# Gated cross-attention and ternary-weight feed-forward layer over eight batches

A Trainium2 kernel in raw Bass, and a series of changes to it. Each change is traced through the code, then its result is given.

Batches run as a software pipeline: step n computes keys and queries for batch n+2, score maxima and values for n+1, attention for n, and the two feed-forward halves for n-1 and n-2. Steps -2 to 1 and 6 to 9 are unrolled, and a loop runs steps 2 to 5 two at a time. The tensor engine writes its side products into two alternating banks `ps_m`, numbered by `Step.names`: `take` waits on `free` until the earlier use of a bank is evicted, and `given` waits on `full` until the matmuls are done. The scalar engine does exponentials and copies, the vector engine statistics and evictions, gpsimd residues and rounding, and the sync queue the DMAs. Counting semaphores order all of it.

## The inputs

The reference program's inputs, by name, type and shape:

~~~text
x: float32 [8, 100, 256]
ctx_1024: float32 [8, 361, 256]
g_xattn: float32 [1]
g_ffn: float32 [1]
L0_xattn_wq_w: float32 [256, 256]
L0_xattn_wk_w: float32 [256, 256]
L0_xattn_wv_w: float32 [256, 256]
L0_xattn_dense_w: float32 [256, 256]
L0_xattn_wq_b: float32 [256]
L0_xattn_wk_b: float32 [256]
L0_xattn_wv_b: float32 [256]
L0_xattn_dense_b: float32 [256]
L0_ffn_w1: float32 [1024, 256]
L0_ffn_b1: float32 [1024]
L0_ffn_w2: float32 [256, 1024]
L0_ffn_b2: float32 [256]
~~~

## The kernel

This version passes the check below.

~~~python
from contextlib import ExitStack
import numpy as np
import concourse.bass as bass
from concourse import mybir
F32 = mybir.dt.float32
BF16 = mybir.dt.bfloat16
I32 = mybir.dt.int32
ALU = mybir.AluOpType
ACT = mybir.ActivationFunctionType
AX_X = mybir.AxisListType.X
NB, LQ, D = 8, 100, 256
LK, NH, DH = 361, 16, 16
F = 1024
P = 128
CH = D // P
FCH = F // P
KEYS = [121, 120, 120]
KOFF = [0, 121, 241]
NC = len(KEYS)
G = 4
UNITS = (NH // G) * NC
KQ = LK + LQ
EPS = 1e-5
SCALE = DH ** -0.5
TWO_ONES = float(np.array([0x3F803F80], np.uint32).view(np.float32)[0])
ROUND = 1.5 * 2.0 ** 23
QMAX = 127.0
TERMS = [(0, 0), (0, 1), (0, 2), (1, 0), (1, 1), (2, 0)]
TR = len(TERMS) * DH
STACKS = sum(1 if k == q else 2 for k, q in TERMS)
MR = 2
class Batch:
    def __init__(self, pair, odd):
        self.pair, self.odd = pair, odd
        self.n = 2 * pair + odd
    def plus(self, d):
        return Batch(self.pair + (self.odd + d) // 2, (self.odd + d) % 2)
def head_of(s):
    return (s % 2) * (NH // 2) + s // 2
def build(nc, x, ctxT, wT, w1T, w2T, cols, rows, out):
    ctx = ExitStack()
    with ctx:
        def sb(name, shape, dt=F32):
            return ctx.enter_context(nc.sbuf_tensor(name, shape, dt))
        def pb(name, shape, dt=F32):
            return ctx.enter_context(nc.psum_tensor(name, shape, dt))
        def sem(name):
            return ctx.enter_context(nc.semaphore(name))
        def pair(name):
            return [sem(f"{name}{n}") for n in range(2)]
        x_sb = sb("x_sb", [LQ, NB, D])
        xb = sb("xb", [LQ, NB, D])
        x1 = sb("x1", [LQ, 2, D])
        ctx_sb = sb("ctx_sb", [P, 2, CH, LK])
        w_sb = sb("w_sb", [P, 4, CH, D])
        w1_sb = sb("w1_sb", [P, CH, F])
        w2_sb = sb("w2_sb", [P, FCH, D])
        w1q = sb("w1q", [P, CH, F], BF16)
        w2q = sb("w2q", [P, FCH, D], BF16)
        col_sb = sb("col_sb", [P, 2, CH])
        row_sb = sb("row_sb", [P, 3 * D + F + 2])
        bv = row_sb[:, 0:D]
        bd = row_sb[:, D:2 * D]
        b2 = row_sb[:, 2 * D:3 * D]
        b1 = row_sb[:, 3 * D:3 * D + F]
        gates = row_sb[:, 3 * D + F:3 * D + F + 2]
        tg = sb("tg", [P, 2])
        bdg = sb("bdg", [P, D])
        b2g = sb("b2g", [P, D])
        ident = sb("ident", [P, P])
        identb = sb("identb", [P, P], BF16)
        ones = sb("ones", [P, P])
        bst = sb("bst", [LQ, NB, 6])
        mv = sb("mv", [LQ, NB, 2])
        ve = sb("ve", [LQ, NB])
        rstd = sb("rstd", [LQ, NB])
        nt = sb("nt", [LQ, 3, NB])
        xn = sb("xn", [LQ, D])
        xnT = sb("xnT", [P, CH, LQ])
        kqf = sb("kqf", [P, CH, KQ])
        res = sb("res", [P, CH, KQ])
        parts = sb("parts", [P, 3, CH, KQ], BF16)
        stk_flat = sb("stk", [TR + MR, 2 * NH * KQ], BF16)
        stk = stk_flat[:, :].rearrange("r (o h k) -> r o h k", o=2, h=NH)
        mx = sb("mx", [LQ, NH])
        nm = sb("nm", [LQ, MR, NH], BF16)
        nmT = sb("nmT", [MR * NH, LQ], BF16)
        va = sb("va", [KEYS[0], 2, NC, NH, 32])
        pr = sb("pr", [KEYS[0], 3, G * LQ])
        raw = sb("raw", [P, NH // G, LQ])
        rden = sb("rden", [LQ, NH])
        cn = sb("cn", [LQ, D])
        cnT = sb("cnT", [P, CH, LQ])
        wsum = sb("wsum", [P, 2])
        wmean = sb("wmean", [P, 2])
        wscale = sb("wscale", [P, 2])
        wdeq = sb("wdeq", [P, 2])
        wjunk = sb("wjunk", [P, CH * F])
        wt = sb("wt", [P, 2, CH * F])
        bstf = sb("bstf", [LQ, 6])
        mvf = sb("mvf", [LQ, 2])
        big = sb("big", [LQ, 2])
        vin = sb("vin", [LQ, 2])
        rs = sb("rs", [LQ, 2])
        ntf = sb("ntf", [LQ, 2, 2])
        am = sb("am", [LQ, 2])
        inv = sb("inv", [LQ, 2])
        fq = sb("fq", [LQ, 2])
        dq = sb("dq", [LQ, 2])
        ss = sb("ss", [LQ, 1])
        xc = sb("xc", [LQ, D])
        xq = sb("xq", [LQ, D])
        q1 = sb("q1", [LQ, D], BF16)
        q1T = sb("q1T", [P, CH, LQ], BF16)
        hb = sb("hb", [LQ, F])
        hg = sb("hg", [LQ, F])
        junk = sb("junk", [LQ, F])
        hq = sb("hq", [LQ, F])
        q2 = sb("q2", [LQ, F], BF16)
        q2T = sb("q2T", [P, FCH, LQ], BF16)
        xb2 = sb("xb2", [LQ, 2, D])
        yo = sb("yo", [LQ, 2, D])
        ps_t = pb("ps_t", [P, 3, 512])
        ps_s = pb("ps_s", [P, 2, 512])
        ps_o = pb("ps_o", [P, 512])
        ps_m = [pb(f"ps_m{n}", [P, 512]) for n in range(2)]
        s_x = sem("s_x")
        s_w = sem("s_w")
        s_col = sem("s_col")
        s_row = sem("s_row")
        s_w1 = sem("s_w1")
        s_w2 = sem("s_w2")
        ctx_loaded = pair("ctx_loaded")
        consts = sem("consts")
        passed = sem("passed")
        x_stats = sem("x_stats")
        w_bounded = sem("w_bounded")
        xb2_ready = sem("xb2_ready")
        v_made = sem("v_made")
        ident_made = sem("ident_made")
        tanh_done = sem("tanh_done")
        bias_gated = sem("bias_gated")
        xb_done = sem("xb_done")
        dve = sem("dve")
        pool = sem("pool")
        act_own = sem("act_own")
        xn_ready = sem("xn_ready")
        xnT_ready = sem("xnT_ready")
        kv_done = sem("kv_done")
        kq_out = sem("kq_out")
        p0_done = sem("p0_done")
        r1_done = sem("r1_done")
        p1_done = sem("p1_done")
        p2_done = sem("p2_done")
        stacked = pair("stacked")
        max_loaded = pair("max_loaded")
        v_ready = sem("v_ready")
        s_full = sem("s_full")
        s_read = sem("s_read")
        nm_ready = sem("nm_ready")
        t_full = sem("t_full")
        exp_done = sem("exp_done")
        pv_done = sem("pv_done")
        raw_done = sem("raw_done")
        cn_ready = sem("cn_ready")
        cnT_ready = sem("cnT_ready")
        full = pair("full")
        free = pair("free")
        w_abs = sem("w_abs")
        w_sum = sem("w_sum")
        w_scaled = sem("w_scaled")
        w_ternary = sem("w_ternary")
        mean_ready = sem("mean_ready")
        factors = sem("factors")
        q1_ready = sem("q1_ready")
        g_done = sem("g_done")
        sq_done = sem("sq_done")
        hq_ready = sem("hq_ready")
        q2_ready = sem("q2_ready")
        y_ready = sem("y_ready")
        out_done = pair("out_done")
        K0_AT, XT_AT, K1_AT, Q_AT = 1, 2, 3, 4
        P0_AT, P1_AT, STEPS_AT, Q1T_AT = 5, 8, 9, 10
        class Step:
            def __init__(self, b, base=0, more=0):
                n = b.n if isinstance(b.n, int) else None
                self.b = b
                self.kqv = n is None or n + 2 < NB
                self.maxs = n is None or -1 <= n < NB - 1
                self.attn = n is None or 0 <= n < NB
                self.up = n is None or 0 <= n - 1 < NB
                self.down = n is None or 0 <= n - 2 < NB
                kqv, up, down, maxs, attn = self.kqv, self.up, self.down, self.maxs, self.attn
                self.names = [name for name, there in [
                    ("K0", kqv), ("xT", kqv), ("K1", kqv), ("Q", kqv), ("q1T", up), ("mT", maxs), ("h0", up), ("h1", up),
                    ("rawT", attn), ("V01", maxs), ("cnT", attn), ("q2T", down), ("V2", maxs),
                    ("dense", attn), ("y", down)] if there]
                self.base, self.more = base, more
            def bank(self, name):
                return (self.base + self.names.index(name)) % 2
            def before(self, name):
                return (self.base + self.names.index(name)) // 2 + self.more
        starts, at = {}, 0
        for b in range(-2, NB + 2):
            starts[b] = at
            at += len(Step(Batch(b // 2, b % 2)).names)
        PAIRS = range(1, NB // 2 - 1)
        PER = starts[2 * PAIRS[0] + 2] - starts[2 * PAIRS[0]]
        assert PER % 2 == 0 and all(starts[2 * p + 2] - starts[2 * p] == PER for p in PAIRS)
        def number_of(n):
            return Step(Batch(n // 2, n % 2), starts[n])
        def steps(eng, one, own=None, links=0):
            for n in range(-2, 2 * PAIRS[0]):
                one(number_of(n))
            with eng.Fori(PAIRS[0], PAIRS[-1] + 1) as i:
                if own:
                    own[1][0] = (i - PAIRS[0]) * links
                    before = own[0][0]
                for odd in range(2):
                    one(Step(Batch(i, odd), starts[2 * PAIRS[0] + odd] - PER * PAIRS[0], PER // 2 * i))
                assert not own or own[0][0] - before == links, own[0][0] - before
            if own:
                own[1][0] = links * (len(PAIRS) - 1)
            for n in range(2 * (PAIRS[-1] + 1), NB + 2):
                one(number_of(n))
        def wait(eng, s, value):
            if not (isinstance(value, int) and value <= 0):
                eng.wait_ge(s, value)
        def take(eng, st, name):
            wait(eng, free[st.bank(name)], st.before(name))
            return ps_m[st.bank(name)]
        def given(eng, st, name):
            eng.wait_ge(full[st.bank(name)], st.before(name) + 1)
            return ps_m[st.bank(name)]
        block = ctx.enter_context(nc.Block())
        @block.sync
        def _(sp):
            sp.dma_start(w_sb[:, :, :, :], wT).then_inc(s_w, 16)
            sp.dma_start(ctx_sb[:, 0], ctxT[0]).then_inc(ctx_loaded[0], 16)
            sp.dma_start(x_sb[:, :, :], x.rearrange("b q d -> q b d")).then_inc(s_x, 16)
            sp.dma_start(col_sb[:, :, :], cols).then_inc(s_col, 16)
            sp.dma_start(row_sb[:, :], rows.partition_broadcast(P)).then_inc(s_row, 16)
            sp.dma_start(ctx_sb[:, 1], ctxT[1]).then_inc(ctx_loaded[1], 16)
            sp.dma_start(w1_sb[:, :, :], w1T).then_inc(s_w1, 16)
            sp.dma_start(w2_sb[:, :, :], w2T).then_inc(s_w2, 16)
            def stack(b, part, count):
                sp.wait_ge((p0_done, p1_done, p2_done)[part], count)
                for t, (kp, qp) in enumerate(TERMS):
                    to = stk[t * DH:(t + 1) * DH, b.odd]
                    if kp == qp == part:
                        sp.dma_start(to, parts[:, part, :, :]).then_inc(stacked[b.odd], 16)
                    elif kp == part:
                        sp.dma_start(to[:, :, 0:LK], parts[:, part, :, 0:LK]).then_inc(stacked[b.odd], 16)
                    elif qp == part:
                        sp.dma_start(to[:, :, LK:KQ], parts[:, part, :, LK:KQ]).then_inc(stacked[b.odd], 16)
            def maxima(b, st):
                sp.wait_ge(free[st.bank("mT")], st.before("mT") + 1)
                sp.dma_start(stk[TR:TR + MR, b.odd, :, LK:KQ], nmT[:, :]).then_inc(max_loaded[b.odd], 16)
            def step(st):
                b = st.b
                made = b.n + 3
                if st.attn and st.kqv:
                    sp.wait_ge(v_made, b.n + 1)
                    sp.sem_inc(passed, 1)
                    sp.dma_start(ctx_sb[:, b.odd], ctxT[bass.ds(b.n + 2, 1)].rearrange("o p c k -> p (o c) k")
                                 ).then_inc(ctx_loaded[b.odd], 16)
                if st.kqv:
                    if not (isinstance(b.n, int) and b.n < 0):
                        sp.wait_ge(t_full, UNITS * (b.n + 1))
                        sp.sem_inc(passed, 1)
                    stack(b.plus(2), 0, made)
                if st.maxs:
                    maxima(b.plus(1), st)
                if st.kqv:
                    stack(b.plus(2), 1, made)
                    stack(b.plus(2), 2, made)
                if st.down:
                    sp.wait_ge(y_ready, b.n - 1)
                    sp.dma_start(out[bass.ds(b.n - 2, 1)].rearrange("o q d -> (o q) d"), yo[:, b.odd]
                                 ).then_inc(out_done[b.odd], 16)
            steps(sp, step)
            for odd in range(2):
                sp.wait_ge(out_done[odd], 16 * (NB // 2))
        @block.gpsimd
        def _(gp):
            n, turns = [0], [0]
            def reach(s, value):
                gp.wait_ge(s, value)
                if not isinstance(value, int):
                    gp.sem_inc(passed, 1)
            def link(ins):
                n[0] += 1
                ins.then_inc(pool, 1)
                reach(pool, n[0] + turns[0])
            link(nc.gpsimd.memset(ident[:, :], 0.0))
            link(nc.gpsimd.affine_select(out=ident[:, :], in_=ident[:, :], compare_op=ALU.not_equal, fill=1.0,
                                         base=0, pattern=[[-1, P]], channel_multiplier=1))
            nc.gpsimd.tensor_copy(identb[:, :], ident[:, :]).then_inc(ident_made, 1)
            nc.gpsimd.memset(ones[:, :], 1.0).then_inc(ident_made, 1)
            gp.wait_ge(ident_made, 2)
            nc.gpsimd.memset(stk_flat[TR:TR + MR, :].bitcast(F32), TWO_ONES).then_inc(consts, 1)
            gp.wait_ge(consts, 1)
            nc.gpsimd.memset(va[:, :, :, :, DH:32], 1.0).then_inc(consts, 1)
            gp.wait_ge(consts, 2)
            def residue(b, part):
                if part == 1:
                    gp.wait_ge(p0_done, b.n + 1)
                    nc.gpsimd.tensor_tensor(res[:, :, :], kqf[:, :, :], parts[:, 0], ALU.subtract).then_inc(r1_done, 1)
                else:
                    gp.wait_ge(p1_done, b.n + 1)
                    nc.gpsimd.tensor_tensor(parts[:, 2], res[:, :, :], parts[:, 1], ALU.subtract).then_inc(p2_done, 1)
            def ternary(k, w, wq, n, last):
                if not last:
                    gp.wait_ge(w_scaled, 1)
                    nc.gpsimd.tensor_scalar(wt[:, k], w, wscale[:, k:k + 1], ROUND, ALU.mult, ALU.add).then_inc(w_ternary, 1)
                else:
                    gp.wait_ge(w_bounded, k + 1)
                    nc.gpsimd.tensor_scalar(wq, wt[:, k], 1.0, -ROUND, ALU.mult, ALU.add).then_inc(w_ternary, 1)
            def x1_bias(b):
                reach(mean_ready, b.n + 1)
                nc.gpsimd.tensor_tensor(xb2[:, b.odd], x1[:, b.odd], b2g[0:LQ, :], ALU.add).then_inc(xb2_ready, 1)
            def up(b):
                reach(factors, b.n + 1)
                link(nc.gpsimd.tensor_scalar(xq[:, :], xc[:, :], fq[:, 0:1], ROUND, ALU.mult, ALU.add))
                nc.gpsimd.tensor_scalar(q1[:, :], xq[:, :], 1.0, -ROUND, ALU.mult, ALU.add).then_inc(q1_ready, 1)
            def down(b):
                reach(hq_ready, b.n + 1)
                nc.gpsimd.tensor_scalar(q2[:, :], hq[:, :], 1.0, -ROUND, ALU.mult, ALU.add).then_inc(q2_ready, 1)
            def step(st):
                b = st.b
                if st.up:
                    x1_bias(b.plus(-1))
                if st.kqv:
                    residue(b.plus(2), 1)
                if st.up:
                    up(b.plus(-1))
                if st.down:
                    down(b.plus(-2))
                if st.kqv:
                    residue(b.plus(2), 2)
                if isinstance(b.n, int) and b.n == -1:
                    gp.wait_ge(bias_gated, 1)
                    nc.gpsimd.tensor_tensor(xb[:, :, :], x_sb[:, :, :], bdg[0:LQ, None, :].to_broadcast([LQ, NB, D]),
                                            ALU.add).then_inc(xb_done, 1)
                if isinstance(b.n, int) and b.n in (-1, 0):
                    for k, w, wq in ((0, w1_sb, w1q), (1, w2_sb, w2q)):
                        ternary(k, w[:, :, :].rearrange("p c f -> p (c f)"), wq[:, :, :].rearrange("p c f -> p (c f)"),
                                CH * F, b.n == 0)
            steps(gp, step, (n, turns), links=2 * 1)
        @block.scalar
        def _(act):
            act.sem_inc(exp_done, 3)
            act.sem_inc(raw_done, 1)
            act.wait_ge(s_row, 16)
            nc.scalar.activation(tg[:, :], gates, ACT.Tanh).then_inc(tanh_done, 1)
            def k_evict(b, st, c):
                ps = given(act, st, f"K{c}")
                if c == 0:
                    wait(act, r1_done, b.n)
                nc.scalar.activation(kqf[:, c, 0:LK], ps[:, 0:LK], ACT.Identity,
                                     bias=col_sb[:, 0, c:c + 1]).then_inc(free[st.bank(f"K{c}")], 1)
            def q_evict(b, st):
                ps = given(act, st, "Q")
                nc.scalar.activation(kqf[:, 0, LK:KQ], ps[:, 0:LQ], ACT.Identity, bias=col_sb[:, 1, 0:1])
                nc.scalar.activation(kqf[:, 1, LK:KQ], ps[:, LQ:2 * LQ], ACT.Identity,
                                     bias=col_sb[:, 1, 1:2]).then_inc(free[st.bank("Q")], 1)
            def xT_evict(b, st):
                ps = given(act, st, "xT")
                nc.scalar.activation(xnT[:, :, :], ps[:, 0:CH * LQ].rearrange("p (c q) -> p c q", c=CH),
                                     ACT.Copy).then_inc(free[st.bank("xT")], 1)
            def part0(b, st):
                act.wait_ge(free[st.bank("Q")], st.before("Q") + 1)
                act.wait_ge(free[st.bank("K1")], st.before("K1") + 1)
                before = b.plus(-1)
                if not (isinstance(b.n, int) and b.n == 0):
                    act.wait_ge(stacked[before.odd], 16 * STACKS * (before.pair + 1))
                nc.scalar.activation(parts[:, 0], kqf[:, :, :], ACT.Copy).then_inc(p0_done, 1)
            def part1(b):
                act.wait_ge(r1_done, b.n + 1)
                nc.scalar.activation(parts[:, 1], res[:, :, :], ACT.Copy).then_inc(p1_done, 1)
            def exps(b, u):
                c = u % NC
                act.wait_ge(t_full, UNITS * b.n + u + 1)
                act.wait_ge(pv_done, UNITS * b.n + u + 1)
                nc.scalar.activation(pr[0:KEYS[c], u % 3, :], ps_t[0:KEYS[c], u % 3, 0:G * LQ], ACT.Exp,
                                     scale=SCALE).then_inc(exp_done, 1)
            def magnitudes(k, w, n):
                wait(act, w_abs, k)
                nc.scalar.activation(wjunk[:, 0:n], w, ACT.Abs, accum_out=wsum[:, k:k + 1]).then_inc(w_abs, 1)
            def q1T_evict(st):
                ps = given(act, st, "q1T").bitcast(BF16)
                nc.scalar.activation(q1T[:, :, :], ps[:, 0:CH * LQ].rearrange("p (c q) -> p c q", c=CH),
                                     ACT.Copy).then_inc(free[st.bank("q1T")], 1)
            def gelu(b, st):
                act.wait_ge(free[st.bank("h0")], st.before("h0") + 1)
                act.wait_ge(free[st.bank("h1")], st.before("h1") + 1)
                nc.scalar.activation(hg[:, :], hb[:, :], ACT.Gelu).then_inc(g_done, 1)
            def squares(b):
                act.wait_ge(g_done, b.n + 1)
                nc.scalar.activation(junk[:, :], hg[:, :], ACT.Square, accum_out=ss[:, :]).then_inc(sq_done, 1)
            def to_steps(b):
                act.wait_ge(factors, b.n + 2)
                nc.scalar.activation(hq[:, :], hg[:, :], ACT.Copy, scale=fq[:, 1:2], bias=ROUND).then_inc(hq_ready, 1)
            def q2T_evict(st):
                ps = given(act, st, "q2T").bitcast(BF16)
                nc.scalar.activation(q2T[:, :, :], ps[:, 0:FCH * LQ].rearrange("p (c q) -> p c q", c=FCH),
                                     ACT.Copy).then_inc(free[st.bank("q2T")], 1)
            def step(st):
                b = st.b
                for u in range(UNITS):
                    if st.attn:
                        exps(b, u)
                    if st.kqv and u in (K0_AT, K1_AT):
                        k_evict(b.plus(2), st, (K0_AT, K1_AT).index(u))
                    if st.kqv and u == XT_AT:
                        xT_evict(b.plus(2), st)
                    if st.kqv and u == Q_AT:
                        q_evict(b.plus(2), st)
                    if st.kqv and u == P0_AT:
                        part0(b.plus(2), st)
                    if st.kqv and u == P1_AT:
                        part1(b.plus(2))
                    if st.down and u == STEPS_AT:
                        to_steps(b.plus(-2))
                    if st.up and u == Q1T_AT:
                        q1T_evict(st)
                if st.attn:
                    act.wait_ge(pv_done, 3 + UNITS * (b.n + 1))
                    nc.scalar.activation(raw[:, :, :], ps_o[:, 0:NH // G * LQ].rearrange("p (g q) -> p g q", q=LQ),
                                         ACT.Copy).then_inc(raw_done, 1)
                if st.up:
                    gelu(b.plus(-1), st)
                if st.attn:
                    ps = given(act, st, "cnT")
                    nc.scalar.activation(cnT[:, :, :], ps[:, 0:CH * LQ].rearrange("p (c q) -> p c q", c=CH),
                                         ACT.Copy).then_inc(free[st.bank("cnT")], 1)
                if st.down:
                    q2T_evict(st)
                if st.up:
                    squares(b.plus(-1))
                if isinstance(b.n, int) and b.n == -1:
                    act.wait_ge(s_w1, 16)
                    magnitudes(0, w1_sb[:, :, :].rearrange("p c f -> p (c f)"), CH * F)
                    act.wait_ge(s_w2, 16)
                    magnitudes(1, w2_sb[:, :, :].rearrange("p c f -> p (c f)"), FCH * D)
            act.wait_ge(s_col, 16)
            steps(act, step)
        @block.vector
        def _(dv):
            n = [0]
            turns = [0]
            def link(ins, between=None):
                n[0] += 1
                ins.then_inc(dve, 1)
                if between:
                    between()
                dv.wait_ge(dve, n[0] + turns[0])
            V = nc.vector
            def rsqrt(y, v, t0, t1, between=None):
                link(V.tensor_scalar(t0.bitcast(I32), v.bitcast(I32), 1, None, ALU.logical_shift_right), between)
                link(V.tensor_scalar(y.bitcast(I32), t0.bitcast(I32), -1, 0x5F3759DF, ALU.mult, ALU.add), between)
                for _ in range(3):
                    link(V.scalar_tensor_tensor(out=t0, in0=y, scalar=-0.5, in1=v, op0=ALU.mult, op1=ALU.mult), between)
                    link(V.tensor_tensor(t1, t0, y, ALU.mult), between)
                    link(V.scalar_tensor_tensor(out=y, in0=t1, scalar=1.5, in1=y, op0=ALU.add, op1=ALU.mult), between)
            dv.wait_ge(s_x, 16)
            for b in range(NB):
                V.bn_stats(bst[:, b, :], x_sb[:, b, :]).then_inc(x_stats, 1)
            for b in range(NB):
                dv.wait_ge(x_stats, b + 1)
                last = V.bn_aggr(mv[:, b, :], bst[:, b, :])
            link(last)
            link(V.tensor_scalar(ve[:, :], mv[:, :, 1], EPS, None, ALU.add))
            rsqrt(rstd[:, :], ve[:, :], nt[:, 0, :], nt[:, 1, :])
            def norm(b):
                at_ = bass.ds(b.n, 1)
                if not (isinstance(b.n, int) and b.n == 0):
                    dv.wait_ge(p0_done, b.n)
                    dv.sem_inc(passed, 1)
                V.tensor_scalar(xn[:, :], x_sb[:, at_, :].rearrange("q o d -> q (o d)"),
                                mv[:, at_, 0], rstd[:, at_], ALU.subtract, ALU.mult).then_inc(xn_ready, 1)
            def maxes(b, lo, hi):
                for s in range(lo, hi):
                    dv.wait_ge(s_full, NH * b.n + s + 1)
                    V.reduce_max(mx[:, s:s + 1], ps_s[0:LQ, s % 2, 0:LK], AX_X).then_inc(s_read, 1)
            def minus_max(b):
                dv.wait_ge(s_read, NH * (b.n + 1))
                link(V.tensor_scalar(nm[:, 0, :], mx[:, :], -1.0, None, ALU.mult))
                V.scalar_tensor_tensor(out=nm[:, 1, :], in0=mx[:, :], scalar=-1.0, in1=nm[:, 0, :],
                                       op0=ALU.mult, op1=ALU.subtract).then_inc(nm_ready, 1)
            def mT_evict(b, st):
                ps = given(dv, st, "mT")
                before = b.plus(-1)
                if not (isinstance(b.n, int) and b.n == 0):
                    dv.wait_ge(max_loaded[before.odd], 16 * (before.pair + 1))
                V.tensor_copy(nmT[:, :], ps.bitcast(BF16)[0:MR * NH, 0:LQ]).then_inc(free[st.bank("mT")], 1)
            def values(b, st, name):
                ps = given(dv, st, name)
                chunks = (0, 1) if name == "V01" else (2,)
                if name == "V2":
                    dv.sem_inc(v_made, 1)
                if not isinstance(b.n, int) or b.n >= 2:
                    dv.wait_ge(pv_done, 3 + UNITS * (b.n - 1))
                for c in chunks:
                    last = V.tensor_tensor(
                        va[0:KEYS[c], b.odd, c, :, 0:DH],
                        ps[0:KEYS[c], (c % 2) * D:(c % 2) * D + D].rearrange("k (h d) -> k h d", d=DH),
                        bv[0:KEYS[c], :].rearrange("k (h d) -> k h d", d=DH), ALU.add)
                last.then_inc(free[st.bank(name)], 1)
            def normalize(b, st):
                ps = given(dv, st, "rawT")[0:LQ, :].rearrange("q (s e) -> q s e", e=32)
                link(V.reciprocal(rden[:, :], ps[:, :, DH]))
                V.tensor_tensor(cn[:, :].rearrange("q (s d) -> q s d", d=DH), ps[:, :, 0:DH],
                                rden[:, :, None].to_broadcast([LQ, NH, DH]), ALU.mult).then_inc(free[st.bank("rawT")], 1)
            def residual(b, st):
                ps = given(dv, st, "dense")
                V.scalar_tensor_tensor(out=x1[:, b.odd], in0=ps[0:LQ, 0:D], scalar=tg[0:LQ, 0:1],
                                       in1=xb[:, bass.ds(b.n, 1), :].rearrange("q o d -> q (o d)"),
                                       op0=ALU.mult, op1=ALU.add).then_inc(free[st.bank("dense")], 1)
                dv.wait_ge(free[st.bank("dense")], st.before("dense") + 1)
            def up_stats(b, between):
                V.bn_stats(bstf[:, :], x1[:, b.odd]).then_inc(dve, 1)
                n[0] += 1
                between()
                dv.wait_ge(dve, n[0] + turns[0])
                dv.sem_inc(passed, 1)
                V.bn_aggr(mvf[:, :], bstf[:, :]).then_inc(mean_ready, 1)
                between()
                dv.wait_ge(mean_ready, b.n + 1)
                link(V.tensor_scalar(xc[:, :], x1[:, b.odd], mvf[:, 0:1], None, ALU.subtract), between)
                V.reduce_max(big[:, 0:1], xc[:, :], AX_X, apply_absolute_value=True)
                link(V.tensor_scalar(vin[:, 0:1], mvf[:, 1:2], 1.0 + EPS, EPS * EPS, ALU.mult, ALU.add), between)
            def down_stats(b, between):
                dv.wait_ge(sq_done, b.n + 1)
                V.reduce_max(big[:, 1:2], hg[:, :], AX_X, apply_absolute_value=True)
                link(V.tensor_scalar(vin[:, 1:2], ss[:, :], 1.0 / F, EPS, ALU.mult, ALU.add), between)
            def scales(up, down, between):
                o = slice(0 if up else 1, 2 if down else 1)
                rsqrt(rs[:, o], vin[:, o], ntf[:, 0, o], ntf[:, 1, o], between)
                link(V.tensor_tensor(am[:, o], big[:, o], rs[:, o], ALU.mult), between)
                link(V.tensor_scalar(am[:, o], am[:, o], 1e-5, None, ALU.max), between)
                link(V.reciprocal(inv[:, o], am[:, o]), between)
                V.scalar_tensor_tensor(out=dq[:, o], in0=am[:, o], scalar=1.0 / QMAX, in1=wdeq[0:LQ, o],
                                       op0=ALU.mult, op1=ALU.mult)
                V.scalar_tensor_tensor(out=fq[:, o], in0=inv[:, o], scalar=QMAX, in1=rs[:, o],
                                       op0=ALU.mult, op1=ALU.mult).then_inc(factors, 1)
            def hidden(st, half):
                ps = given(dv, st, f"h{half}")
                at_ = slice(half * (F // 2), (half + 1) * (F // 2))
                V.scalar_tensor_tensor(out=hb[:, at_], in0=ps[0:LQ, :], scalar=dq[:, 0:1], in1=b1[0:LQ, at_],
                                       op0=ALU.mult, op1=ALU.add).then_inc(free[st.bank(f"h{half}")], 1)
            def result(b, st):
                ps = given(dv, st, "y")
                if not isinstance(b.n, int) or b.n >= 2:
                    dv.wait_ge(out_done[b.odd], 16 * b.pair)
                V.scalar_tensor_tensor(out=yo[:, b.odd], in0=ps[0:LQ, 0:D], scalar=dq[:, 1:2], in1=xb2[:, b.odd],
                                       op0=ALU.mult, op1=ALU.add).then_inc(free[st.bank("y")], 1)
                dv.wait_ge(free[st.bank("y")], st.before("y") + 1)
                dv.sem_inc(y_ready, 1)
            def step(st):
                b, place = st.b, [0]
                quiet = 6 if st.up else 0
                def between():
                    at_ = place[0] - quiet
                    place[0] += 1
                    if st.maxs and 0 <= at_ < NH:
                        maxes(b.plus(1), at_, at_ + 1)
                if st.kqv:
                    norm(b.plus(2))
                if st.down:
                    down_stats(b.plus(-2), between)
                if st.up:
                    up_stats(b.plus(-1), between)
                if st.up or st.down:
                    scales(st.up, st.down, between)
                while place[0] - quiet < NH:
                    between()
                if st.maxs:
                    minus_max(b.plus(1))
                if st.maxs:
                    mT_evict(b.plus(1), st)
                if st.up:
                    hidden(st, 0)
                    hidden(st, 1)
                if st.attn:
                    normalize(b, st)
                if st.maxs:
                    values(b.plus(1), st, "V01")
                    values(b.plus(1), st, "V2")
                if st.attn:
                    residual(b, st)
                if st.down:
                    result(b.plus(-2), st)
                if isinstance(b.n, int) and b.n == 0:
                    for k in range(2):
                        dv.wait_ge(w_ternary, k + 1)
                        V.tensor_scalar(wt[:, k], wt[:, k], ROUND + 1.0, ROUND - 1.0, ALU.min, ALU.max).then_inc(w_bounded, 1)
                if isinstance(b.n, int) and b.n == -2:
                    dv.wait_ge(s_row, 16)
                    dv.wait_ge(tanh_done, 1)
                    V.tensor_scalar(bdg[:, :], bd, tg[:, 0:1], None, ALU.mult).then_inc(bias_gated, 1)
                    V.tensor_scalar(b2g[:, :], b2, tg[:, 1:2], None, ALU.mult).then_inc(bias_gated, 1)
                if isinstance(b.n, int) and b.n == -1:
                    dv.wait_ge(w_sum, 1)
                    link(V.tensor_scalar(wmean[:, :], ps_o[:, 0:2], 1.0 / (F * D), 1e-5, ALU.mult, ALU.max))
                    link(V.tensor_copy(wdeq[:, 0:1], wmean[:, 0:1]))
                    link(V.tensor_tensor(wdeq[:, 1:2], wmean[:, 1:2], tg[:, 1:2], ALU.mult))
                    V.reciprocal(wscale[:, :], wmean[:, :]).then_inc(w_scaled, 1)
                    dv.wait_ge(xb_done, 1)
            dv.wait_ge(s_row, 16)
            dv.wait_ge(consts, 2)
            steps(dv, step, (n, turns), links=2 * 20)
        @block.tensor
        def _(pe):
            MM = nc.tensor.matmul
            pe.sem_inc(pv_done, 3)
            def xT(b, st):
                ps = take(pe, st, "xT")
                pe.wait_ge(xn_ready, b.n + 1)
                for c in range(CH):
                    last = nc.tensor.transpose(ps[:, c * LQ:(c + 1) * LQ], xn[:, c * P:(c + 1) * P], ident[0:LQ, 0:LQ])
                last.then_inc(full[st.bank("xT")], 1)
            def keys(b, st, half):
                ps = take(pe, st, f"K{half}")
                if half == 0:
                    pe.wait_ge(ctx_loaded[b.odd], 16 * (b.pair + 1))
                for c in range(CH):
                    last = MM(ps[:, 0:LK], w_sb[:, 1, c, half * P:(half + 1) * P], ctx_sb[:, b.odd, c, :],
                              start=(c == 0), stop=(c == CH - 1))
                last.then_inc(full[st.bank(f"K{half}")], 1)
            def queries(b, st):
                ps = take(pe, st, "Q")
                pe.wait_ge(free[st.bank("xT")], st.before("xT") + 1)
                for half in range(CH):
                    for c in range(CH):
                        last = MM(ps[:, half * LQ:(half + 1) * LQ], w_sb[:, 0, c, half * P:(half + 1) * P],
                                  xnT[:, c, :], start=(c == 0), stop=(c == CH - 1))
                last.then_inc(full[st.bank("Q")], 1)
            def values(b, st, name):
                ps = take(pe, st, name)
                for k in ((0, 1) if name == "V01" else (2,)):
                    at_ = (k % 2) * D
                    for c in range(CH):
                        last = MM(ps[0:KEYS[k], at_:at_ + D], ctx_sb[:, b.odd, c, KOFF[k]:KOFF[k] + KEYS[k]],
                                  w_sb[:, 2, c, :], start=(c == 0), stop=(c == CH - 1))
                last.then_inc(full[st.bank(name)], 1)
            def scores_q(b, lo, hi):
                for s in range(lo, hi):
                    if s == 0:
                        pe.wait_ge(stacked[b.odd], 16 * STACKS * (b.pair + 1))
                    wait(pe, s_read, NH * b.n + s - 1)
                    MM(ps_s[0:LQ, s % 2, 0:LK], stk[0:TR, b.odd, s, LK:KQ], stk[0:TR, b.odd, s, 0:LK],
                       start=True, stop=True).then_inc(s_full, 1)
            def mT(b, st):
                ps = take(pe, st, "mT")
                pe.wait_ge(nm_ready, b.n + 1)
                nc.tensor.transpose(ps.bitcast(BF16)[0:MR * NH, 0:LQ], nm[:, :, :].rearrange("q m s -> q (m s)"),
                                    identb[0:LQ, 0:LQ]).then_inc(full[st.bank("mT")], 1)
            def scores_k(b, u):
                g, c = u // NC, u % NC
                if u == 0:
                    pe.wait_ge(max_loaded[b.odd], 16 * (b.pair + 1))
                pe.wait_ge(exp_done, UNITS * b.n + u + 1)
                for j in range(G):
                    s = g * G + j
                    last = MM(ps_t[0:KEYS[c], u % 3, j * LQ:(j + 1) * LQ],
                              stk[:, b.odd, s, KOFF[c]:KOFF[c] + KEYS[c]], stk[:, b.odd, s, LK:KQ],
                              start=True, stop=True)
                last.then_inc(t_full, 1)
            def mix(b, u):
                g, c = u // NC, u % NC
                if u == 0:
                    pe.wait_ge(raw_done, b.n + 1)
                    if isinstance(b.n, int) and b.n == 0:
                        pe.wait_ge(w_scaled, 1)
                pe.wait_ge(exp_done, 3 + UNITS * b.n + u + 1)
                for j in range(G):
                    last = MM(ps_o[32 * j:32 * j + 32, g * LQ:(g + 1) * LQ], va[0:KEYS[c], b.odd, c, g * G + j, :],
                              pr[0:KEYS[c], u % 3, j * LQ:(j + 1) * LQ], start=(c == 0), stop=(c == NC - 1))
                last.then_inc(pv_done, 1)
            def rawT(b, st):
                ps = take(pe, st, "rawT")
                pe.wait_ge(raw_done, b.n + 2)
                for g in range(NH // G):
                    last = nc.tensor.transpose(ps[0:LQ, g * P:(g + 1) * P], raw[:, g, :], ident[:, :])
                last.then_inc(full[st.bank("rawT")], 1)
            def cnT_(b, st):
                ps = take(pe, st, "cnT")
                pe.wait_ge(free[st.bank("rawT")], st.before("rawT") + 1)
                for c in range(CH):
                    last = nc.tensor.transpose(ps[:, c * LQ:(c + 1) * LQ], cn[:, c * P:(c + 1) * P], ident[0:LQ, 0:LQ])
                last.then_inc(full[st.bank("cnT")], 1)
            def dense(b, st):
                ps = take(pe, st, "dense")
                pe.wait_ge(free[st.bank("cnT")], st.before("cnT") + 1)
                for c in range(CH):
                    last = MM(ps[0:LQ, 0:D], cnT[:, c, :], w_sb[:, 3, c, :], start=(c == 0), stop=(c == CH - 1))
                last.then_inc(full[st.bank("dense")], 1)
            def up_T(b, st):
                ps = take(pe, st, "q1T").bitcast(BF16)
                pe.wait_ge(q1_ready, b.n + 1)
                for c in range(CH):
                    last = nc.tensor.transpose(ps[:, c * LQ:(c + 1) * LQ], q1[:, c * P:(c + 1) * P], identb[0:LQ, 0:LQ])
                last.then_inc(full[st.bank("q1T")], 1)
            def up_mm(b, st, half):
                ps = take(pe, st, f"h{half}")
                if half == 0:
                    pe.wait_ge(free[st.bank("q1T")], st.before("q1T") + 1)
                    if isinstance(b.n, int) and b.n == 0:
                        pe.wait_ge(w_ternary, 4)
                for c in range(CH):
                    last = MM(ps[0:LQ, :], q1T[:, c, :], w1q[:, c, half * (F // 2):(half + 1) * (F // 2)],
                              start=(c == 0), stop=(c == CH - 1))
                last.then_inc(full[st.bank(f"h{half}")], 1)
            def down_T(b, st):
                ps = take(pe, st, "q2T").bitcast(BF16)
                pe.wait_ge(q2_ready, b.n + 1)
                for c in range(FCH):
                    last = nc.tensor.transpose(ps[:, c * LQ:(c + 1) * LQ], q2[:, c * P:(c + 1) * P], identb[0:LQ, 0:LQ])
                last.then_inc(full[st.bank("q2T")], 1)
            def down_mm(st):
                ps = take(pe, st, "y")
                pe.wait_ge(free[st.bank("q2T")], st.before("q2T") + 1)
                for c in range(FCH):
                    last = MM(ps[0:LQ, 0:D], q2T[:, c, :], w2q[:, c, :], start=(c == 0), stop=(c == FCH - 1))
                last.then_inc(full[st.bank("y")], 1)
            HEADS_BY = [0, 1, 2, 4, 5, 7, 8, 10, 11, 13, 14, 15, 16]
            def step(st):
                b = st.b
                for u in range(UNITS):
                    if st.attn:
                        scores_k(b, u)
                    if st.kqv and u in (K0_AT, K1_AT):
                        keys(b.plus(2), st, (K0_AT, K1_AT).index(u))
                    if st.kqv and u == XT_AT:
                        xT(b.plus(2), st)
                    if st.kqv and u == Q_AT:
                        queries(b.plus(2), st)
                    if st.maxs:
                        scores_q(b.plus(1), HEADS_BY[u], HEADS_BY[u + 1])
                    if st.attn and u > 0:
                        mix(b, u - 1)
                    if st.up and u == Q1T_AT:
                        up_T(b.plus(-1), st)
                if st.attn:
                    mix(b, UNITS - 1)
                if st.maxs:
                    mT(b.plus(1), st)
                if st.up:
                    up_mm(b.plus(-1), st, 0)
                    up_mm(b.plus(-1), st, 1)
                if st.attn:
                    rawT(b, st)
                if st.maxs:
                    values(b.plus(1), st, "V01")
                if st.attn:
                    cnT_(b, st)
                if st.down:
                    down_T(b.plus(-2), st)
                if st.maxs:
                    values(b.plus(1), st, "V2")
                if st.attn:
                    dense(b, st)
                if st.down:
                    down_mm(st)
                if isinstance(b.n, int) and b.n == -1:
                    pe.wait_ge(w_abs, 2)
                    MM(ps_o[:, 0:2], ones[:, :], wsum[:, :], start=True, stop=True).then_inc(w_sum, 1)
            pe.wait_ge(ident_made, 2)
            pe.wait_ge(s_w, 16)
            pe.wait_ge(consts, 2)
            steps(pe, step)
IN = ["x", "ctxT", "wT", "w1T", "w2T", "cols", "rows"]
def kernel(x, ctx_1024, g_xattn, g_ffn, L0_xattn_wq_w, L0_xattn_wk_w, L0_xattn_wv_w, L0_xattn_dense_w,
           L0_xattn_wq_b, L0_xattn_wk_b, L0_xattn_wv_b, L0_xattn_dense_b,
           L0_ffn_w1, L0_ffn_b1, L0_ffn_w2, L0_ffn_b2):
    import concourse.bacc as bacc
    from concourse.bass_utils import run_bass_kernel_spmd
    a = {k: np.asarray(v) for k, v in locals().items() if isinstance(v, (np.ndarray,)) or hasattr(v, "shape")}
    kq = np.array([[(c * (NH // 2) + p % 8) * DH + p // 8 for p in range(P)] for c in range(CH)]).ravel()
    sd = np.array([head_of(s) * DH + d for s in range(NH) for d in range(DH)])
    def columns(w):
        return w.T.reshape(w.shape[1] // P, P, w.shape[0]).transpose(1, 0, 2)
    arrays = {
        "x": a["x"],
        "ctxT": a["ctx_1024"].transpose(0, 2, 1).reshape(NB, CH, P, LK).transpose(0, 2, 1, 3),
        "wT": np.stack([columns(a["L0_xattn_wq_w"][kq]), columns(a["L0_xattn_wk_w"][kq]),
                        columns(a["L0_xattn_wv_w"][sd]), columns(a["L0_xattn_dense_w"][:, sd])], axis=1),
        "w1T": columns(a["L0_ffn_w1"]),
        "w2T": columns(a["L0_ffn_w2"]),
        "cols": np.stack([a["L0_xattn_wk_b"][kq].reshape(CH, P).T, a["L0_xattn_wq_b"][kq].reshape(CH, P).T], axis=1),
        "rows": np.concatenate([a["L0_xattn_wv_b"][sd], a["L0_xattn_dense_b"], a["L0_ffn_b2"], a["L0_ffn_b1"],
                                a["g_xattn"], a["g_ffn"]]),
    }
    arrays = {k: np.ascontiguousarray(v) for k, v in arrays.items()}
    nc = bacc.Bacc("TRN2", target_bir_lowering=False, num_devices=1)
    ins = [nc.dram_tensor(k, arrays[k].shape, mybir.dt.from_np(arrays[k].dtype), kind="ExternalInput").ap() for k in IN]
    out = nc.dram_tensor("out", (NB, LQ, D), F32, kind="ExternalOutput").ap()
    build(nc, *ins, out)
    r = run_bass_kernel_spmd(nc, [arrays], core_ids=[0])
    return r.results[0]["out"]
~~~

## The check

Each version is built for the chip and then run in the instruction-level simulator with its race detector on. The run must end, and the outputs must be finite and agree with the reference within bounds. A version can fail by a data race (a PSUM bank conflict among them), a semaphore race, a deadlock, NaN or inf, wrong values, a read of memory that it has not written, or a refusal by the build. The simulator fills memory that was never written with NaN and refuses most reads of bytes that still belong to an earlier tile.

## Change 1, to the kernel above

~~~diff
--- before.py
+++ after.py
@@ -135,8 +135,6 @@
         passed = sem("passed")
         x_stats = sem("x_stats")
         w_bounded = sem("w_bounded")
-        xb2_ready = sem("xb2_ready")
-        v_made = sem("v_made")
         ident_made = sem("ident_made")
         tanh_done = sem("tanh_done")
         bias_gated = sem("bias_gated")
@@ -192,8 +190,8 @@
                 self.down = n is None or 0 <= n - 2 < NB
                 kqv, up, down, maxs, attn = self.kqv, self.up, self.down, self.maxs, self.attn
                 self.names = [name for name, there in [
-                    ("K0", kqv), ("xT", kqv), ("K1", kqv), ("Q", kqv), ("q1T", up), ("mT", maxs), ("h0", up), ("h1", up),
-                    ("rawT", attn), ("V01", maxs), ("cnT", attn), ("q2T", down), ("V2", maxs),
+                    ("K0", kqv), ("xT", kqv), ("K1", kqv), ("Q", kqv), ("q1T", up), ("h0", up), ("h1", up),
+                    ("mT", maxs), ("rawT", attn), ("V01", maxs), ("cnT", attn), ("q2T", down), ("V2", maxs),
                     ("dense", attn), ("y", down)] if there]
                 self.base, self.more = base, more
             def bank(self, name):
@@ -259,11 +257,6 @@
             def step(st):
                 b = st.b
                 made = b.n + 3
-                if st.attn and st.kqv:
-                    sp.wait_ge(v_made, b.n + 1)
-                    sp.sem_inc(passed, 1)
-                    sp.dma_start(ctx_sb[:, b.odd], ctxT[bass.ds(b.n + 2, 1)].rearrange("o p c k -> p (o c) k")
-                                 ).then_inc(ctx_loaded[b.odd], 16)
                 if st.kqv:
                     if not (isinstance(b.n, int) and b.n < 0):
                         sp.wait_ge(t_full, UNITS * (b.n + 1))
@@ -316,10 +309,9 @@
                 else:
                     gp.wait_ge(w_bounded, k + 1)
                     nc.gpsimd.tensor_scalar(wq, wt[:, k], 1.0, -ROUND, ALU.mult, ALU.add).then_inc(w_ternary, 1)
-            def x1_bias(b):
+            def up(b):
                 reach(mean_ready, b.n + 1)
-                nc.gpsimd.tensor_tensor(xb2[:, b.odd], x1[:, b.odd], b2g[0:LQ, :], ALU.add).then_inc(xb2_ready, 1)
-            def up(b):
+                link(nc.gpsimd.tensor_tensor(xb2[:, b.odd], x1[:, b.odd], b2g[0:LQ, :], ALU.add))
                 reach(factors, b.n + 1)
                 link(nc.gpsimd.tensor_scalar(xq[:, :], xc[:, :], fq[:, 0:1], ROUND, ALU.mult, ALU.add))
                 nc.gpsimd.tensor_scalar(q1[:, :], xq[:, :], 1.0, -ROUND, ALU.mult, ALU.add).then_inc(q1_ready, 1)
@@ -328,16 +320,13 @@
                 nc.gpsimd.tensor_scalar(q2[:, :], hq[:, :], 1.0, -ROUND, ALU.mult, ALU.add).then_inc(q2_ready, 1)
             def step(st):
                 b = st.b
-                if st.up:
-                    x1_bias(b.plus(-1))
                 if st.kqv:
                     residue(b.plus(2), 1)
+                    residue(b.plus(2), 2)
                 if st.up:
                     up(b.plus(-1))
                 if st.down:
                     down(b.plus(-2))
-                if st.kqv:
-                    residue(b.plus(2), 2)
                 if isinstance(b.n, int) and b.n == -1:
                     gp.wait_ge(bias_gated, 1)
                     nc.gpsimd.tensor_tensor(xb[:, :, :], x_sb[:, :, :], bdg[0:LQ, None, :].to_broadcast([LQ, NB, D]),
@@ -346,7 +335,7 @@
                     for k, w, wq in ((0, w1_sb, w1q), (1, w2_sb, w2q)):
                         ternary(k, w[:, :, :].rearrange("p c f -> p (c f)"), wq[:, :, :].rearrange("p c f -> p (c f)"),
                                 CH * F, b.n == 0)
-            steps(gp, step, (n, turns), links=2 * 1)
+            steps(gp, step, (n, turns), links=2 * 2)
         @block.scalar
         def _(act):
             act.sem_inc(exp_done, 3)
@@ -410,6 +399,9 @@
                 for u in range(UNITS):
                     if st.attn:
                         exps(b, u)
+                    if st.attn and st.kqv and u == 0:
+                        act.dma_start(ctx_sb[:, b.odd], ctxT[bass.ds(b.n + 2, 1)].rearrange("o p c k -> p (o c) k")
+                                      ).then_inc(ctx_loaded[b.odd], 16)
                     if st.kqv and u in (K0_AT, K1_AT):
                         k_evict(b.plus(2), st, (K0_AT, K1_AT).index(u))
                     if st.kqv and u == XT_AT:
@@ -497,8 +489,6 @@
             def values(b, st, name):
                 ps = given(dv, st, name)
                 chunks = (0, 1) if name == "V01" else (2,)
-                if name == "V2":
-                    dv.sem_inc(v_made, 1)
                 if not isinstance(b.n, int) or b.n >= 2:
                     dv.wait_ge(pv_done, 3 + UNITS * (b.n - 1))
                 for c in chunks:
@@ -577,11 +567,11 @@
                     between()
                 if st.maxs:
                     minus_max(b.plus(1))
-                if st.maxs:
-                    mT_evict(b.plus(1), st)
                 if st.up:
                     hidden(st, 0)
                     hidden(st, 1)
+                if st.maxs:
+                    mT_evict(b.plus(1), st)
                 if st.attn:
                     normalize(b, st)
                 if st.maxs:
@@ -724,7 +714,7 @@
                 for c in range(FCH):
                     last = MM(ps[0:LQ, 0:D], q2T[:, c, :], w2q[:, c, :], start=(c == 0), stop=(c == FCH - 1))
                 last.then_inc(full[st.bank("y")], 1)
-            HEADS_BY = [0, 1, 2, 4, 5, 7, 8, 10, 11, 13, 14, 15, 16]
+            HEADS_BY = [0, 0, 0, 1, 2, 4, 6, 8, 9, 11, 13, 14, 16]
             def step(st):
                 b = st.b
                 for u in range(UNITS):
@@ -744,11 +734,11 @@
                         up_T(b.plus(-1), st)
                 if st.attn:
                     mix(b, UNITS - 1)
-                if st.maxs:
-                    mT(b.plus(1), st)
                 if st.up:
                     up_mm(b.plus(-1), st, 0)
                     up_mm(b.plus(-1), st, 1)
+                if st.maxs:
+                    mT(b.plus(1), st)
                 if st.attn:
                     rawT(b, st)
                 if st.maxs:
~~~

The change moves the `ctx_sb` reload from the sync queue to the scalar queue without `v_made`, places `mT` after `h0` and `h1`, reorders the gpsimd work and redistributes `HEADS_BY`. Two things are to be checked: whether every matmul reading `ctx_sb[:, b.odd]` has finished once `exps(b, 0)` passes its `t_full` wait, and whether `Step.names`, the tensor order and the vector evictions agree on `mT`.

For batch n, `keys` read `ctx_sb[:, b.odd]` in step n-2 and `values` for `V01` and `V2` in step n-1. `scores_k(b, 0)` of step n follows them on the tensor queue and raises `t_full` to 12n+1. The Trainium skill's page "TensorE: Matmul & The Clock Gate" states that matmuls complete in program order, so every read is over when `act.wait_ge(t_full, UNITS * b.n + u + 1)` passes. The reload is issued in unit 0, before `k_evict` waits in unit 1, so the `ctx_loaded` wait in `keys` can be met.

In step 1 the names give `h0` use 26, `h1` 27, `mT` 28, `rawT` 29 and `V01` 30. The tensor engine issues them in that order, and the vector engine evicts `h0`, `h1`, `mT`, `rawT`, `V01`. `mT` needs 14 releases of bank 0, the last by `hidden(st, 0)`; `V01` needs 15, the last by `mT_evict`. Each release stands ahead of the eviction that depends on it.

On gpsimd `up` makes two links, four per loop turn, matching `links=2 * 2`. `HEADS_BY` still covers heads 0 to 15. `factors` follows the maxima of at most 13 heads, and head 12 is now issued in tensor unit 9, which needs no exponential past unit 7, so the waits of `to_steps` in scalar unit 9 and of `up_T` in unit 10 can be met. `residue(b.plus(2), 2)`, now ahead of `up`, waits on the scalar engine's `part1` in unit 8, which precedes both.

Verdict: it passes the check.

Result: the version passed the check.

## Change 2, to the kernel above

~~~diff
--- before.py
+++ after.py
@@ -429,7 +429,9 @@
                     nc.scalar.activation(raw[:, :, :], ps_o[:, 0:NH // G * LQ].rearrange("p (g q) -> p g q", q=LQ),
                                          ACT.Copy).then_inc(raw_done, 1)
                 if st.up:
-                    gelu(b.plus(-1), st)
+                    q1T_evict(st)
+                if st.down:
+                    to_steps(b.plus(-2))
                 if st.attn:
                     ps = given(act, st, "cnT")
                     nc.scalar.activation(cnT[:, :, :], ps[:, 0:CH * LQ].rearrange("p (c q) -> p c q", c=CH),
@@ -437,7 +439,7 @@
                 if st.down:
                     q2T_evict(st)
                 if st.up:
-                    squares(b.plus(-1))
+                    gelu(b.plus(-1), st)
                 if isinstance(b.n, int) and b.n == -1:
                     act.wait_ge(s_w1, 16)
                     magnitudes(0, w1_sb[:, :, :].rearrange("p c f -> p (c f)"), CH * F)
~~~

The change edits the scalar engine's tail of each step, putting calls of `q1T_evict` and `to_steps` where `gelu` stood and `gelu` where `squares` stood, with the loop over `UNITS` untouched. Two things are to be checked: whether `sq_done` and `ss` are still produced for each batch that `down_stats` awaits, and whether `free` rises exactly once per use of the `q1T` bank.

`squares` raises `sq_done` and fills `ss`, and the diff replaces its call with `gelu`. `down_stats` waits with `dv.wait_ge(sq_done, b.n + 1)`, first for batch 0 in step 2, where it needs 1 against a count of 0. That wait could never pass, but step 1 comes before it.

The unit loop still calls `q1T_evict(st)` at `u == Q1T_AT`, and the tail now calls it again after the copy into `raw`. In step 1 `q1T` is use 25 and `h0` use 27, both in bank 1. The call in unit 10 raises `free[1]` to 13, which satisfies both `free` waits of `up_mm(b.plus(-1), st, 0)`. The second call waits for `full[1]` at 13, already met, and writes all of `q1T` again.

The tensor engine has followed the scalar engine through the exponential of unit 11, because `mix(b, UNITS - 1)` waits on it; the second eviction is issued after that. Nothing orders this write against the `h0` matmuls that read `q1T`: a data race. `free[1]` also rises twice for one use.

Verdict: it fails with a data race.

Result: the version failed with a data race.

~~~text
RaceCondition: Single-core race (core 0)
READ(q1T) without proper synchronization with prior op WRITE(q1T) which is Activation instruction #60, but this READ is only synchronized with Activation instructions through #58.
Prior Instruction I-522 : ACT Activation wait:S[full1]>=13 out=[dt.bfloat16@q1T_set:[[200, 128], [1, 200]]] in=[dt.bfloat16@ps_m1_set:[[1024, 128], [1, 200]], 0, 1, 0] func=ActivationFunctionType.Copy  update:S[free1]++1
Current Instruction I-2385 :  PE Matmult wait:S[w_ternary]>=4 out=[dt.float32@ps_m1_set:[[512, 100], [1, 512]]] in=[dt.bfloat16@w1q_set:[[2048, 128], [1, 512]], dt.bfloat16@q1T_set:[[200, 128], [1, 100]]] start_tensor_calc=True stop_tensor_calc=False tile_size=(128, 128) tile_position=(0, 0) 
~~~

## Change 3, to the kernel above

~~~diff
--- before.py
+++ after.py
@@ -472,11 +472,9 @@
             link(last)
             link(V.tensor_scalar(ve[:, :], mv[:, :, 1], EPS, None, ALU.add))
             rsqrt(rstd[:, :], ve[:, :], nt[:, 0, :], nt[:, 1, :])
+            P0_AT, P1_AT = 9, 15
             def norm(b):
                 at_ = bass.ds(b.n, 1)
-                if not (isinstance(b.n, int) and b.n == 0):
-                    dv.wait_ge(p0_done, b.n)
-                    dv.sem_inc(passed, 1)
                 V.tensor_scalar(xn[:, :], x_sb[:, at_, :].rearrange("q o d -> q (o d)"),
                                 mv[:, at_, 0], rstd[:, at_], ALU.subtract, ALU.mult).then_inc(xn_ready, 1)
             def maxes(b, lo, hi):
@@ -494,11 +492,19 @@
                 if not (isinstance(b.n, int) and b.n == 0):
                     dv.wait_ge(max_loaded[before.odd], 16 * (before.pair + 1))
                 V.tensor_copy(nmT[:, :], ps.bitcast(BF16)[0:MR * NH, 0:LQ]).then_inc(free[st.bank("mT")], 1)
+            def part0(b, st):
+                dv.wait_ge(free[st.bank("Q")], st.before("Q") + 1)
+                dv.wait_ge(free[1 - st.bank("Q")], st.before("K1") + 1)
+                before = b.plus(-1)
+                if not (isinstance(b.n, int) and b.n == 0):
+                    dv.wait_ge(stacked[before.odd], 16 * STACKS * (before.pair + 1))
+                V.tensor_copy(parts[:, 0], kqf[:, :, :]).then_inc(p0_done, 1)
+            def part1(b):
+                dv.wait_ge(r1_done, b.n + 1)
+                V.tensor_copy(parts[:, 1], res[:, :, :]).then_inc(p1_done, 1)
             def values(b, st, name):
                 ps = given(dv, st, name)
                 chunks = (0, 1) if name == "V01" else (2,)
-                if name == "V2":
-                    dv.sem_inc(v_made, 1)
                 if not isinstance(b.n, int) or b.n >= 2:
                     dv.wait_ge(pv_done, 3 + UNITS * (b.n - 1))
                 for c in chunks:
~~~

The change removes the `p0_done` wait from `norm` and the `v_made` increment from the vector engine's `values`, and defines vector versions of `part0` and `part1` with local step constants. Two things are to be checked: whether the sync engine's `v_made` wait before reloading `ctx_sb` can still be met, and whether `xn` is overwritten only after the `xT` transposes of the previous batch have read it.

`sp.wait_ge(v_made, b.n + 1)` guards the `ctx_sb` reload, first in step 0, where it needs 1. The diff removes `dv.sem_inc(v_made, 1)`, the increment it counted, so the sync queue would stop there with a count of 0. That fault lies in step 0; the vector engine meets the other one in step -1.

`norm` writes the whole of the single buffer `xn`: batch 0 in step -2, batch 1 in step -1. The removed `dv.wait_ge(p0_done, b.n)` demanded 1 before the second write, and `p0_done` follows the `Q` eviction, hence the `xT` transposes and the first `norm`. Between the two writes the vector engine now waits only on `s_row` and `tanh_done`, which are raised by a DMA and by the scalar engine and say nothing about `xn`.

The second write is therefore unordered against the first; the Trainium skill's page "VectorE: DVE Perf Modes" says the drain between vector operations is no data-visibility fence. It is equally unordered against batch 0's transposes, so on a chip they could read batch 1's rows. This is a data race on `xn`.

Verdict: it fails with a data race.

Result: the version failed with a data race.

~~~text
RaceCondition: Single-core race (core 0)
WRITE(xn) without proper synchronization with prior op WRITE(xn) which is DVE instruction #29, but this WRITE is only synchronized with DVE instructions through #28.
Prior Instruction I-950 : DVE TensorScalarPtr wait:S[consts]>=2 out=[dt.float32@xn_set:[[256, 100], [1, 256]]] in=[dt.float32@x_sb_set:[[2048, 100], [1, 256]], dt.float32@mv_set:[[16, 100], [2, 1]], dt.float32@rstd_set:[[8, 100], [1, 1]]] op0=AluOpType.subtract reverse0=False op1=AluOpType.mult reverse1=False apply_transpose=False is_tensor_scalar_addr=False is_scalar_tensor_tensor=False is_tensor_tensor_scan=False negate_second_output=False  update:S[xn_ready]++1
[cut]
~~~

## Change 4, to the kernel above

~~~diff
--- before.py
+++ after.py
@@ -585,8 +585,10 @@
                 if st.attn:
                     normalize(b, st)
                 if st.maxs:
-                    values(b.plus(1), st, "V01")
                     values(b.plus(1), st, "V2")
+                if st.up:
+                    hidden(st, 0)
+                    hidden(st, 1)
                 if st.attn:
                     residual(b, st)
                 if st.down:
@@ -724,17 +726,17 @@
                 for c in range(FCH):
                     last = MM(ps[0:LQ, 0:D], q2T[:, c, :], w2q[:, c, :], start=(c == 0), stop=(c == FCH - 1))
                 last.then_inc(full[st.bank("y")], 1)
-            HEADS_BY = [0, 1, 2, 4, 5, 7, 8, 10, 11, 13, 14, 15, 16]
+            HEADS_BY = [0, 0, 1, 2, 4, 5, 7, 8, 10, 11, 13, 14, 16]
             def step(st):
                 b = st.b
                 for u in range(UNITS):
                     if st.attn:
                         scores_k(b, u)
-                    if st.kqv and u in (K0_AT, K1_AT):
-                        keys(b.plus(2), st, (K0_AT, K1_AT).index(u))
-                    if st.kqv and u == XT_AT:
+                    if st.kqv and u in (4, 5):
+                        keys(b.plus(2), st, u - 4)
+                    if st.kqv and u == 5:
                         xT(b.plus(2), st)
-                    if st.kqv and u == Q_AT:
+                    if st.kqv and u == 6:
                         queries(b.plus(2), st)
                     if st.maxs:
                         scores_q(b.plus(1), HEADS_BY[u], HEADS_BY[u + 1])
~~~

The change drops the vector `V01` call, adds `hidden` calls after `V2`, moves the tensor engine's `keys`, `xT` and `queries` to later units and alters `HEADS_BY`. Two things are to be checked: whether chunks 0 and 1 of `va` are written and the `V01` bank's `free` raised, and whether the scalar engine's `K0` wait at `K0_AT` can be met before `mix` needs later `exps`.

The memset of `va` covers columns `DH:32`; columns `0:DH` come from the vector engine's `values`. In step -1 that engine now handles only `V2`, which fills chunk 2 of slot 0. Those columns of chunks 0 and 1 stay unwritten, and `V01`, use 9 in bank 1, is never released. In step 0 the tensor engine reaches `mix(b, 0)` in unit 1. Its waits are met: `raw_done` is 1 from the start, `w_scaled` is 1, and `exp_done` reaches 4 with the exponential of unit 0. Its matmuls read `va[0:KEYS[c], b.odd, c, g * G + j, :]` with `c` equal to 0, all 32 columns, 16 of them never written.

The scalar engine's `k_evict` for `K0` still stands at unit 1, behind `exps(b, 1)`, and needs `full[1]` at 6. `keys` now stand at unit 4, behind `mix(b, 2)` in unit 3, which needs `exp_done` at 6 while only 5 are counted. That circle, and `take` for `K0` needing 5 releases of bank 1 against 4, both lie beyond unit 1. The unwritten read comes first.

Verdict: it reads memory that it has not written, or goes out of bounds.

Result: the version read memory that it had not written, or went out of bounds.

~~~text
RuntimeError: Attempt to read data for sbuf tensor va (id: 37) accessed memory that's partially uninitialized
~~~

## Change 5, to the kernel above

~~~diff
--- before.py
+++ after.py
@@ -740,25 +740,25 @@
                         scores_q(b.plus(1), HEADS_BY[u], HEADS_BY[u + 1])
                     if st.attn and u > 0:
                         mix(b, u - 1)
-                    if st.up and u == Q1T_AT:
-                        up_T(b.plus(-1), st)
                 if st.attn:
                     mix(b, UNITS - 1)
                 if st.maxs:
+                    values(b.plus(1), st, "V01")
                     mT(b.plus(1), st)
                 if st.up:
-                    up_mm(b.plus(-1), st, 0)
-                    up_mm(b.plus(-1), st, 1)
+                    up_T(b.plus(-1), st)
                 if st.attn:
                     rawT(b, st)
                 if st.maxs:
-                    values(b.plus(1), st, "V01")
+                    values(b.plus(1), st, "V2")
+                if st.up:
+                    up_mm(b.plus(-1), st, 0)
                 if st.attn:
                     cnT_(b, st)
+                if st.up:
+                    up_mm(b.plus(-1), st, 1)
                 if st.down:
                     down_T(b.plus(-2), st)
-                if st.maxs:
-                    values(b.plus(1), st, "V2")
                 if st.attn:
                     dense(b, st)
                 if st.down:
~~~

The change reorders the tensor engine's step, moving `up_T` after the unit loop, `V01` ahead of `mT`, and `V2` and the `up_mm` halves among the transposes, with `Step.names` unchanged. Two things are to be checked: whether `up_T` can run before the scalar engine's `q1T_evict` at `Q1T_AT` holds back later `exps`, and whether the `free` count that `take` demands for `V01` is reachable there.

`q1T_evict(st)` runs in the scalar engine's unit 10, ahead of `exps(b, 11)`. `up_T` now follows `mix(b, UNITS - 1)`, which in step 1 needs `exp_done` at 27, while the 3 initial counts, 12 from step 0 and 11 from units 0 to 10 make 26. The scalar engine would wait for `up_T`, and `up_T` for `exps(b, 11)`. This circle needs `st.up`, which first holds in step 1.

In step 0 the unchanged names give `mT` number 15 and `V01` number 17, both in bank 1. `take` for `V01` waits until `free[1]` reaches 8, and the eighth earlier use, after 1, 3, 5, 7, 9, 11 and 13, is `mT`. The tensor engine now issues `values(b.plus(1), st, "V01")` before `mT(b.plus(1), st)`.

So it parks with `free[1]` at 7. `mT_evict` waits for `full[1]` at 8, which stands at 7 because `mT` is behind the parked wait. `maxima` on the sync queue waits for the same release. In step -1 the two names, numbers 8 and 9, fell in different banks, so that step passes. Step 0 deadlocks before step 1 is reached.

Verdict: it deadlocks.

Result: the version deadlocked.

~~~text
DeadlockException: Deadlock detected!
simulate(): machine quiescent with 29 timeline(s) still parked — deadlock:
  core 0 I-100: parked on SemWait { wait: SyncWait { sync_type: semaphore, id: 146, ant_name: Some("free1"), wait_mode: sem_ge_imm, wait_value: Some(8), wait_reg: None }, receive_overhead_ns: 0 }
  core 0 I-1051: parked on SemWait { wait: SyncWait { sync_type: semaphore, id: 144, ant_name: Some("full1"), wait_mode: sem_ge_imm, wait_value: Some(8), wait_reg: None }, receive_overhead_ns: 11 }
  core 0 I-2167: parked on DeviceAcquire { device: Engine { engine: PE, component: WAIT_STAGE }, role: OTHER, parts: DeviceParts { mask: 65535, mode: 0 } }
[cut]
~~~
